# A change to a kernel

A Trainium2 kernel in raw Bass. Each change is traced through the code before it is run; then its result is given, and at the end why.

## The inputs

From the reference program:

~~~python
kernel_name = 'mk_seq_preln_d1_jaxref_r4_1ec1fd'
~~~

The reference program's inputs, by name, type and shape:

~~~text
L0_attn_u: float32 [2, 4096, 256]
L0_attn_W_in: float32 [4640, 256]
L0_attn_conv_w: float32 [4352, 4]
L0_attn_conv_b: float32 [4352]
L0_attn_z_bias: float32 [256]
L0_attn_D: float32 [32]
L0_attn_W_out: float32 [256, 256]
L0_ffn_weight: float32 [256, 256]
L0_ffn_bias: float32 [256]
L0_ffn_delta_w: float32 [256, 8]
L0_ffn_delta_act: float32 [1]
~~~

## The kernel

This version passes the check below. Parts that the changes do not touch are left out, as marked.

~~~python
from contextlib import ExitStack
import concourse.bass as bass
from concourse import mybir
ALU = mybir.AluOpType
ACT = mybir.ActivationFunctionType
F32, F16, BF16, I32 = mybir.dt.float32, mybir.dt.float16, mybir.dt.bfloat16, mybir.dt.int32
AX = mybir.AxisListType
P = 128
D = 256
KT = D // P
NH = 32
HD = D // NH
# ... lines 13 to 16 left out
NSUB = T // P
# ... lines 18 to 37 left out
class Steps:
    def __init__(self, sem, names, lead=0):
        self.sem, self.names, self.lead = sem, names.split(), lead
    def after(self, name, turn):
        return (turn + self.lead) * len(self.names) + self.names.index(name) + 1
    def turns(self, n):
        return (n + self.lead) * len(self.names)
class Dmas:
    def __init__(self, sem):
        self.sem = sem
    def done(self, n):
        return n * 16 + 16
def build(nc, u, w_in, conv_w, conv_b, z_bias, d_skip, w_out, f_w, f_b, f_dw, f_da, constf, constb, out):
    NB, L, _ = u.shape
    BPB = L // T
    NBLK = NB * BPB
    NG = NBLK * NP
    u_v = u.rearrange("b (n s p) d -> (b n) p s d", p=P, s=NSUB)
    out_v = out.rearrange("b (n h s p) d -> (b n) h p s d", p=P, s=NSUB // 2, h=2)
    with ExitStack() as ctx:
        def sb(name, shape, dt=F32):
            return ctx.enter_context(nc.sbuf_tensor(name, shape, dt))
        def sem(name):
            return ctx.enter_context(nc.semaphore(name))
        cs_d = nc.dram_tensor("cs_d", [NBLK, NH, 3, T], BF16).ap()
        ecs_d = nc.dram_tensor("ecs_d", [NBLK, NH, T], F32).ap()
        yd_d = nc.dram_tensor("yd_d", [NBLK, D, T], F32).ap()
        yo_d = nc.dram_tensor("yo_d", [NBLK, NP, P, P], F32).ap()
# ... lines 66 to 107 left out
        XRB = sb("XRB", [P, 2, 2 * D])
# ... lines 109 to 121 left out
        XR = [XRB[:, 0, :], XRB[:, 1, :]]
# ... lines 123 to 141 left out
        psN3 = psN.rearrange("n (a c) -> n a c", c=CS)
        psGb = psG.bitcast(BF16)[:, 0:512]
        ld_const, ld_fb, ld_rc = sem("ld_const"), sem("ld_fb"), sem("ld_rc")
# ... lines 145 to 151 stand in the diff
        w_dve = Steps(sem("w_dve"), "max floor expo scale undo par")
        w_act = Steps(sem("w_act"), "scaled")
        t_pe = Steps(sem("t_pe"), "t")
        t_act = Steps(sem("t_act"), "high", lead=2)
        t_dve = Steps(sem("t_dve"), "low", lead=2)
        o_dve = Steps(sem("o_dve"), "wout amax floor expo inv step inv2 xs clip bits clamp up q wq wq2 wq3 "
                                    "p1 r1 p2 r2 p3")
        r_dve = Steps(sem("r_dve"), "b1 s1 b2 s2 b3")
        o_act = Steps(sem("o_act"), "tanh down up")
        o_pe = Steps(sem("o_pe"), "wout wq")
        l_dve = Steps(sem("l_dve"), "stats aggr eps norm0 norm1")
        l_pool = Steps(sem("l_pool"), "rstd")
        a_pe = Steps(sem("a_pe"), "ut0 ut1 a wdt d0 xt z0 z1")
        a_act = Steps(sem("a_act"), "uh0 uh1 abs e ln wd ecs wdt d0 xd z0 z1 ez lz sig", lead=1)
        a_dve = Steps(sem("a_dve"), "ul0 ul1 halo relu dt cs tail p1 r1 p2 r2 p3 dm", lead=1)
        a_pool = Steps(sem("a_pool"), "xw0 xw gz", lead=1)
        h_pe = Steps(sem("h_pe"), "xt d0", lead=1)
        h_act = Steps(sem("h_act"), "xd d0", lead=1)
        h_pool = Steps(sem("h_pool"), "xw0 xw xs", lead=1)
        f_pe = Steps(sem("f_pe"), "b c", lead=3)
        f_act = Steps(sem("f_act"), "b3 b2 c3 c2", lead=3)
        f_dve = Steps(sem("f_dve"), "b0 b1 c0 c1", lead=3)
        f_pool = Steps(sem("f_pool"), "b c", lead=3)
        b_pe = Steps(sem("b_pe"), "t s n d", lead=2)
        b_act = Steps(sem("b_act"), "btk lm", lead=2)
        b_dve = Steps(sem("b_dve"), "carry scan", lead=2)
# ... lines 178 to 186 stand in the diff
        blk = ctx.enter_context(nc.Block())
        N_CONST = 8 + 2 * NSUB + 3
        N_RC = 8
        def at(i):
            return bass.ds(i, 1)
        def conv_turn(b, v, last):
            return b * (NP + 1) + (v if v < 14 or last and v < 10 else v - 1) - (1 if last and v > 10 else 0)
        def first_block(b):
            return isinstance(b, int) and b == 0
        def pair_turn(b, j, last=False):
            return conv_turn(b, FRONT.index(j), last)
        def run_blocks(engine, body):
            body(0, 0, c=False, tail=False)
            body(1, 1, tail=False)
            if UNROLLED:
                for b in range(2, NBLK - 2):
                    body(b, b % 2)
            else:
                with engine.Fori(0, (NBLK - 4) // 2) as k:
                    for p in range(2):
                        body(k * 2 + 2 + p, p)
            body(NBLK - 2, 0, ln=False)
# ... lines 209 to 215 stand in the diff
                sync.dma_start(LNU[:, :, :], u_v[b]).then_inc(ld_u, 16)
            def load_weights(c):
                if c >= 2:
# ... lines 219 to 254 left out
            def load_rows(b, j, g):
                e = j % 2
                if j == 0:
                    sync.wait_ge(st_cs.sem, st_cs.done((b + 1) * CS_DMAS))
# ... lines 259 to 264 left out
            def store_y(b, j, g):
# ... lines 266 to 268 left out
                sync.dma_start(yd_d[b][rows].rearrange("r (c l) -> c r l", l=Q), YSB[e][:, 0:Q]
                               ).then_inc(st_y[e].sem, 16)
                sync.dma_start(yo_d[b][j], YSB[e][:, Q:3 * Q]).then_inc(st_y[e].sem, 16)
            def store_sums(b):
                sync.wait_ge(a_dve.sem, a_dve.after("p3", b))
                for s in range(NSUB):
                    sync.dma_start(cs_d[b][:, :, s * P:(s + 1) * P], CSP[s * NH:(s + 1) * NH, :, :]
                                   ).then_inc(st_cs.sem, 16)
                sync.wait_ge(a_act.sem, a_act.after("ecs", b))
                sync.dma_start(ecs_d[b].rearrange("h (s t) -> s h t", s=NSUB), AB[:, 6, :]).then_inc(st_cs.sem, 16)
            def load_c(b):
                for e in range(2):
                    sync.wait_ge(st_y[e].sem, st_y[e].done((b + 1) * (NP // 2 * YST_DMAS)))
# ... lines 282 to 285 left out
                for half in range(2):
                    cols = slice(half * HT, (half + 1) * HT)
                    for ct in range(2):
                        pairs = yo_d[b].rearrange("j (s r) t -> s j r t", s=NSUB)[:, ct * (NP // 2):(ct + 1) * (NP // 2)]
                        for s in range(2):
                            sync.dma_start(YO[half][:, ct, s * P:(s + 1) * P],
                                           pairs[half * 2 + s, :, 0:16, :]).then_inc(ld_y, 16)
                    sync.dma_start(YD[half], yd_d[b].rearrange("(c p) t -> p c t", p=P)[:, :, cols]).then_inc(ld_y, 16)
                sync.wait_ge(c_dve.sem, c_dve.after("res1", b - 1))
# ... lines 295 to 301 stand in the diff
                    if v >= 2 and FRONT[v - 2] not in ("X", "Z"):
                        store_y(b, FRONT[v - 2], g0 + FRONT[v - 2])
                    if v < 2 and c:
                        store_y(b - 1, NP - 2 + v, g0 - 2 + v)
                    if FRONT[v] not in ("X", "Z") and not (FRONT[v] == NP - 1 and not a):
                        j = FRONT[v] + 1
                        load_rows(b if j < NP else b + 1, j % NP, g0 + j)
                    if v == 2 and c:
# ... lines 310 to 321 stand in the diff
            sync.dma_start(IDB[:, :], constb[:, 0:P]).then_inc(ld_const, 16)
            sync.dma_start(ONESB[:, :], constb[0:3, 640:768]).then_inc(ld_const, 16)
            sync.dma_start(FDA[:, :], f_da.rearrange("(a b) -> a b", a=1).broadcast_to([P, 1])).then_inc(ld_const, 16)
# ... lines 325 to 350 left out
            for i in range(3):
                sync.dma_start(FBP[i:i + 1, :], FBS[:, i, :]).then_inc(ld_fb, 16)
            run_blocks(sync, body)
# ... lines 354 to 363 stand in the diff
            return ap.rearrange("p (h t) -> p h t", h=2)
        def tap(tile, k):
            return tile[:, :, k + 1:k + 1 + HT]
        @blk.vector
        def _(dve):
# ... lines 369 to 374 left out
            for steps in (t_dve, a_dve, b_dve, m_dve, c_dve):
# ... lines 376 to 393 left out
            def l_norm(b, half):
                dve.wait_ge(l_pool.sem, l_pool.after("rstd", b))
                for s in (half * 2, half * 2 + 1):
# ... lines 397 to 447 left out
            def scan(b, j, g):
                if j == 0:
                    dve.wait_ge(a_act.sem, a_act.after("d0", b))
                if j == NP // 2:
                    dve.wait_ge(h_act.sem, h_act.after("d0", b))
# ... lines 453 to 463 left out
            def a_low(b, p, i):
# ... lines 465 to 467 left out
                v_.scalar_tensor_tensor(UT[p][:, :, 1, cols], split(psG, HT), U_SCALE, UT[p][:, :, 0, cols],
                                        ALU.mult, ALU.subtract).then_inc(a_dve.sem, 1)
            def a_halo(b, p):
                v_.tensor_scalar(UT[p][:, :, :, 0:HALO], UT[1 - p][:, :, :, T:T + HALO], keep[:, at(b * NP)], None,
                                 ALU.mult).then_inc(a_dve.sem, 1)
            def a_then(b):
                def then(ins, name):
                    ins.then_inc(a_dve.sem, 1)
                    dve.wait_ge(a_dve.sem, a_dve.after(name, b))
                return then
            def a_relu(b):
                dve.wait_ge(a_act.sem, a_act.after("abs", b))
                v_.tensor_scalar(AB[:, 0, :], psG[:, 0:P], UNDO[:, 4:5], 0.0, ALU.mult, ALU.max).then_inc(a_dve.sem, 1)
            def a_sums(b):
                then = a_then(b)
                dve.wait_ge(a_act.sem, a_act.after("ln", b))
                dve.wait_ge(a_dve.sem, a_dve.after("relu", b))
# ... lines 485 to 487 left out
                v_.tensor_tensor(split(AB[:, 7, :], Q), cs[:, :, Q - 1:Q].broadcast_to([P, 2, Q]), cs, ALU.subtract
                                 ).then_inc(a_dve.sem, 1)
            def a_parts(b):
                then = a_then(b)
                dve.wait_ge(st_cs.sem, st_cs.done(b * CS_DMAS))
# ... lines 493 to 496 left out
                v_.tensor_copy(CSP[:, 2, :], AB[:, 4, :]).then_inc(a_dve.sem, 1)
            def a_chunks(b):
                dve.wait_ge(a_act.sem, a_act.after("ecs", b))
                dve.wait_ge(h_pe.sem, h_pe.after("d0", b - 1))
                ends = split(AB[:, 6, :], Q)[:, :, Q - 1].unsqueeze(1).broadcast_to([P, NP * NSUB, 2])
                v_.tensor_tensor(DM[:, :, :, :].rearrange("h j s c -> h (j s) c"), ends,
                                 MK4[:, :, :].rearrange("h j s -> h (j s)").unsqueeze(2).broadcast_to([P, NP * NSUB, 2]),
                                 ALU.mult).then_inc(a_dve.sem, 1)
            def c_then(b):
                def then(ins, name):
                    ins.then_inc(c_dve.sem, 1)
                    dve.wait_ge(c_dve.sem, c_dve.after(name, b))
# ... lines 509 to 515 stand in the diff
            def c_stats(b, i):
                dve.wait_ge(c_dve.sem, c_dve.after(f"res{i}", b))
                for s in range(2):
                    k = v_.bn_stats(STC[:, i, s, :], XR[i][:, s * D:(s + 1) * D])
                k.then_inc(c_dve.sem, 1)
            def c_sums(b, i):
                dve.wait_ge(c_dve.sem, c_dve.after(f"stats{i}", b))
                for s in range(2):
                    k = v_.bn_aggr(MVC[:, i, s, :], STC[:, i, s, :])
                k.then_inc(c_dve.sem, 1)
                dve.wait_ge(c_dve.sem, c_dve.after(f"aggr{i}", b))
                v_.tensor_scalar(VEC[:, i, :], MVC[:, i, :, 1], EPS, None, ALU.add).then_inc(c_dve.sem, 1)
# ... lines 528 to 538 left out
            def round_bits(then, x):
                then(v_.tensor_scalar(QM[:, :].bitcast(I32), QX[:, :].bitcast(I32), EXPONENT, None, ALU.bitwise_and),
                     "bits" + x)
            def round_clamp(then, x):
                then(v_.tensor_scalar(QM[:, :], QM[:, :], 1.0, 4.0, ALU.max, ALU.min), "clamp" + x)
            def round_up(then, x):
                then(v_.scalar_tensor_tensor(QX[:, :], QM[:, :], MAGIC, QX[:, :], ALU.mult, ALU.add), "up" + x)
            def round_down(then, x):
                then(v_.scalar_tensor_tensor(QX[:, :], QM[:, :], -MAGIC, QX[:, :], ALU.mult, ALU.add), "q" + x)
            def c_norm(b, i):
                dve.wait_ge(c_pool.sem, c_pool.after(f"rstd{i}", b))
                for s in range(2):
                    cols = slice(s * D, (s + 1) * D)
                    k = v_.tensor_scalar(QX[:, cols], XR[i][:, cols], MVC[:, i, s, 0:1], RSTDC[:, i, s:s + 1],
                                         ALU.subtract, ALU.mult)
                k.then_inc(c_dve.sem, 1)
                dve.wait_ge(c_dve.sem, c_dve.after(f"norm{i}", b))
                exponents(c_then(b), str(i), QX[:, :])
            def c_scale(b, i):
                c_then(b)(v_.scalar_tensor_tensor(split(QX[:, :]), split(QX[:, :]), FS[:, 2, 2 * NQB:2 * NQB + 1],
                                                  q_inv.unsqueeze(2).broadcast_to([P, 2 * NQB, QB]),
                                                  ALU.mult, ALU.mult), f"xs{i}")
                clipped(c_then(b), str(i))
            def c_quantised(b, i):
                dve.wait_ge(c_dve.sem, c_dve.after(f"q{i}", b))
                if i:
                    dve.wait_ge(c_pe.sem, c_pe.after("xqt0", b))
                else:
                    dve.wait_ge(c_pe.sem, c_pe.after("xqt1", b - 1))
                v_.tensor_tensor(split(XQ[:, :]), split(QX[:, :]),
                                 q_step.unsqueeze(2).broadcast_to([P, 2 * NQB, QB]), ALU.mult).then_inc(c_dve.sem, 1)
            def c_out(b, i):
                dve.wait_ge(c_pe.sem, c_pe.after(f"ffn{i}", b))
                v_.tensor_tensor(XR[i], psG, XR[i], ALU.add).then_inc(c_dve.sem, 1)
# ... lines 573 to 584 left out
            def o_round():
                round_bits(o_then, "")
                round_clamp(o_then, "")
                round_up(o_then, "")
# ... lines 589 to 612 left out
            def body(b, p, a=True, c=True, tail=True, ln=True):
                g0 = b * NP
                for v in range(SLOTS):
# ... lines 616 to 619 left out
                    tv = conv_turn(b, v, not a)
# ... lines 621 to 624 left out
                        conv_first(tv, 0, front, BC[front % 2][:, 0, :])
                    if v == 0 and a:
# ... lines 627 to 652 stand in the diff
                        masked(gb)
                    if front == "X":
                        if a:
                            conv_first(tv, 1, W_X, XC[1 - p][:, 1, :])
# ... lines 657 to 701 stand in the diff
                        o_round()
                    if v == 16 and not c:
# ... lines 704 to 715 left out
            v_.memset(UT[0][:, :, :, 0:HALO], 0.0).then_inc(a_dve.sem, 1)
            w_scales(1, 8)
            a_relu(0)
# ... lines 719 to 739 left out
            bias_parts()
            carry(0, 0)
# ... lines 742 to 747 stand in the diff
            c_quantised(NBLK - 2, 1)
            c_out(NBLK - 2, 1)
            t = NBLK - 1
            c_res(t, 0)
            c_stats(t, 0)
            c_sums(t, 0)
# ... lines 754 to 770 stand in the diff
            c_quantised(t, 1)
            c_out(t, 1)
        @blk.gpsimd
        def _(pool):
# ... lines 775 to 779 left out
            pool.sem_inc(f_pool.sem, f_pool.turns(-1))
            pool.wait_ge(zeroed, 2)
            def add_taps(tv, tile, dst):
                name = "bc"[tile]
                pool.wait_ge(f_dve.sem, f_dve.after(name + "1", tv))
                g_.tensor_tensor(dst, dst, TAP[tile][:, :], ALU.add).then_inc(f_pool.sem, 1)
            def root(dst, src, steps):
                g_.tensor_tensor(dst, src, POW[:, 0:src.shape[1]], ALU.pow).then_inc(steps.sem, 1)
            def weighted(ct, half, p):
                rows = slice(half * Q, (half + 1) * Q)
# ... lines 790 to 792 left out
                return g_.tensor_tensor(w[:, :, heads, half:16:2], x[:, :, heads, half * 16:half * 16 + HD],
# ... lines 794 to 800 left out
            def a_weighted(b, p):
                if not first_block(b):
                    pool.wait_ge(b_pe.sem, b_pe.after("n", b * NP - NP // 2 - 1))
                pool.wait_ge(a_act.sem, a_act.after("xd", b))
                weigh_halves(a_pool, b, p, 0)
            def h_weighted(b, p):
                pool.wait_ge(b_pe.sem, b_pe.after("n", b * NP - 1))
                pool.wait_ge(h_act.sem, h_act.after("xd", b))
                weigh_halves(h_pool, b, p, 1)
            def h_skip(b, p, ct):
                if ct == 0:
                    pool.wait_ge(h_pe.sem, h_pe.after("xt", b))
# ... lines 813 to 821 left out
            def c_step(b, name, p, i):
                cols = slice(i * HT, (i + 1) * HT)
                if name == "yo":
                    pool.wait_ge(ld_y, (b + 1) * (Y_DMAS * 16))
                    ins = g_.tensor_tensor(YO[i], YO[i], ECS[:, :, cols], ALU.mult)
                elif name == "yd":
                    pool.wait_ge(c_pool.sem, c_pool.after(f"yo{i}", b))
                    ins = g_.tensor_tensor(YO[i], YO[i], YD[i], ALU.add)
                elif name == "yx":
                    pool.wait_ge(h_pool.sem, h_pool.after("xs", b))
                    pool.wait_ge(c_pool.sem, c_pool.after(f"yd{i}", b))
                    ins = g_.tensor_tensor(YO[i], YO[i], XC[p][:, :, cols], ALU.add)
                else:
                    pool.wait_ge(a_pool.sem, a_pool.after("gz", b))
                    pool.wait_ge(c_pool.sem, c_pool.after(f"yx{i}", b))
                    ins = g_.tensor_tensor(YO[i], YO[i], GZ[p][:, :, cols], ALU.mult)
                ins.then_inc(c_pool.sem, 1)
            def c_root(b, i):
                pool.wait_ge(c_dve.sem, c_dve.after(f"eps{i}", b))
# ... lines 841 to 844 left out
            def body(b, p, a=True, c=True, tail=True, ln=True):
                for v in range(SLOTS):
                    front = FRONT[v]
                    tv = conv_turn(b, v, not a)
# ... lines 849 to 851 left out
                    elif front != "Z":
                        add_taps(tv, 0, BC[front % 2][:, 0, :])
# ... lines 854 to 874 stand in the diff
                        if a:
# ... lines 876 to 889 stand in the diff
                        h_skip(b, p, 1)
                    if v == 16 and a:
# ... lines 892 to 896 left out
            pool.wait_ge(f_pool.sem, f_pool.after("c", -1))
# ... lines 898 to 902 left out
            for i in range(2):
                for name in ("yo", "yd", "yx", "gate"):
                    c_step(NBLK - 1, name, 1, i)
            for i in range(2):
                c_root(NBLK - 1, i)
        @blk.scalar
        def _(act):
# ... lines 910 to 917 left out
            for steps in (t_act, a_act, h_act, b_act, y_act, c_act):
# ... lines 919 to 942 left out
            def conv_next(tv, tile, pair):
# ... lines 944 to 946 left out
                act.wait_ge(f_pool.sem, f_pool.after(name, tv - 1))
# ... lines 948 to 956 left out
            def outputs(j, g, n):
                e = j % 2
                act.wait_ge(st_y[e].sem, st_y[e].done(n))
# ... lines 960 to 968 left out
            def a_logs(b):
                act.wait_ge(a_act.sem, a_act.after("abs", b))
# ... lines 971 to 973 left out
            def a_decays(b):
                act.wait_ge(a_dve.sem, a_dve.after("tail", b))
                a_.activation(AB[:, 8, :], AB[:, 7, :], ACT.Exp).then_inc(a_act.sem, 1)
                act.wait_ge(st_cs.sem, st_cs.done(b * CS_DMAS))
                a_.activation(AB[:, 6, :], AB[:, 5, :], ACT.Exp).then_inc(a_act.sem, 1)
            def a_weights(b, p):
                if not first_block(b):
                    act.wait_ge(h_pool.sem, h_pool.after("xw", b - 2))
                act.wait_ge(a_pe.sem, a_pe.after("wdt", b))
                a_.activation(WDT[p][:, :, :].rearrange("p s h -> p (s h)"), psG[:, 0:P], ACT.Copy
                              ).then_inc(a_act.sem, 1)
# ... lines 985 to 988 left out
            def token_rows(ct):
                heads = slice(ct * (NH // 2), (ct + 1) * (NH // 2))
                for half in range(2):
                    rows = slice(half * Q, (half + 1) * Q)
                    x = XD[rows, :, :].rearrange("p s (h w) -> p s h w", w=32)
                    i = a_.activation(x[:, :, heads, half * 16:half * 16 + HD],
                                      psG[rows, :].rearrange("p (s h q) -> p s h q", s=NSUB, q=HD), ACT.Copy)
                return i
            def a_rows(b):
                if not first_block(b):
                    act.wait_ge(b_dve.sem, b_dve.after("scan", b * NP - NP // 2 - 1))
                act.wait_ge(a_pe.sem, a_pe.after("d0", b))
                decay_rows(0).then_inc(a_act.sem, 1)
            def a_tokens(b):
                if not first_block(b):
# ... lines 1004 to 1007 left out
            def h_tokens(b):
                act.wait_ge(y_pe.sem, y_pe.after("y", b * NP - 1))
                act.wait_ge(h_pool.sem, h_pool.after("xw", b - 1))
                act.wait_ge(h_pe.sem, h_pe.after("xt", b))
                token_rows(1).then_inc(h_act.sem, 1)
            def h_rows(b):
                act.wait_ge(b_dve.sem, b_dve.after("scan", b * NP - 1))
                act.wait_ge(h_pe.sem, h_pe.after("d0", b))
                decay_rows(1).then_inc(h_act.sem, 1)
# ... lines 1017 to 1038 left out
            def body(b, p, a=True, c=True, tail=True, ln=True):
                g0 = b * NP
                for v in range(SLOTS):
# ... lines 1042 to 1048 left out
                    tv = conv_turn(b, v, not a)
# ... lines 1050 to 1069 left out
                    if v == 1 and a:
                        a_high(b + 1, 1 - p, 1)
                    if v == 2 and a:
# ... lines 1073 to 1087 stand in the diff
                    if v == 15 and a:
                        a_exp(b + 1, 1 - p)
                    if front == "X":
# ... lines 1091 to 1104 left out
                    if v == 6 and a:
                        a_weights(b + 1, 1 - p)
# ... lines 1107 to 1121 left out
            a_decays(0)
            for i in range(3, 7):
                w_high(i)
            a_weights(0, 0)
# ... lines 1126 to 1146 left out
            c_tokens(NBLK - 2, 1)
            c_tokens(NBLK - 1, 0)
            c_tokens(NBLK - 1, 1)
        @blk.tensor
        def _(pe):
# ... lines 1152 to 1154 left out
            for steps in (h_pe, b_pe, y_pe, c_pe):
# ... lines 1156 to 1176 left out
            def project(ps_tile, w, p):
                for half in range(2):
                    i = products(ps_tile[:, half, 0:HALO + HT], w, UT[p], slice(half * HT, half * HT + HALO + HT))
                return i
            def project_z(ps_tile, w, p):
                for half in range(2):
                    i = products(ps_tile[:, half, 0:HT], w, UT[p], slice(half * HT + HALO, half * HT + HALO + HT))
                return i
            def tokens(tv, e, g):
                pe.wait_ge(f_pool.sem, f_pool.after("b", tv))
# ... lines 1187 to 1204 left out
            def decays(e, h):
                pe.wait_ge(ld_rows[e], (h + 1) * (ROW_DMAS * 16))
                out_t = psT.rearrange("p (h s l) -> p s h l", h=2, l=Q)
                for sub in range(NSUB):
                    for half in range(2):
                        c8 = sub * 2 + half
                        i = mm(out_t[half * Q:(half + 1) * Q, sub], RS[e][:, c8, :],
                               RM[e][:, c8, :].rearrange("r (h l) -> r h l", h=2), start=True, stop=True)
                i.then_inc(b_pe.sem, 1)
            def scores(tv, e, g):
                pe.wait_ge(f_pool.sem, f_pool.after("c", tv))
                pe.wait_ge(y_act.sem, y_act.after("ysb", g - 1))
                for sub in range(NSUB):
                    for half in range(2):
                        for h in range(2):
                            t = sub * P + half * Q
                            i = mm(psS[half * Q:(half + 1) * Q, h, sub * Q:(sub + 1) * Q],
# ... lines 1222 to 1224 left out
            def outputs(b, j, g):
                e = j % 2
                if j == 0:
                    pe.wait_ge(a_act.sem, a_act.after("xd", b))
                if j == NP // 2:
                    pe.wait_ge(h_act.sem, h_act.after("xd", b))
                pe.wait_ge(y_act.sem, y_act.after("ysb", g - 1))
                pe.wait_ge(m_dve.sem, m_dve.after("m", g))
                for half in range(2):
                    for sub in range(NSUB):
                        t = sub * P + half * Q
                        mm(psY[sub * 32:sub * 32 + 16, Q + half * Q:2 * Q + half * Q], SCR[:, j, :, 2 * sub + half],
# ... lines 1237 to 1243 left out
            def u_transpose(b, i):
                pe.wait_ge(l_dve.sem, l_dve.after("norm1" if i else "norm0", b))
# ... lines 1246 to 1250 left out
            def a_project(b, p):
                pe.wait_ge(a_act.sem, a_act.after("uh1", b))
                pe.wait_ge(a_dve.sem, a_dve.after("ul1", b))
# ... lines 1254 to 1257 left out
            def a_weights(b):
                pe.wait_ge(a_act.sem, a_act.after("wd", b))
                transpose(psG[:, 0:P], AB[:, 8, :]).then_inc(a_pe.sem, 1)
# ... lines 1261 to 1264 left out
            def a_rows(b):
                pe.wait_ge(a_dve.sem, a_dve.after("dm", b))
                decay_ends(0, a_pe)
            def h_rows(b):
                decay_ends(1, h_pe)
            def x_transpose(p, ct, steps):
                for s in range(NSUB):
                    i = transpose(psG[:, s * P:(s + 1) * P], XC[p][:, ct, s * P:(s + 1) * P])
                i.then_inc(steps.sem, 1)
            def c_project(b, i):
                pe.wait_ge(c_pool.sem, c_pool.after(f"gate{i}", b))
# ... lines 1276 to 1280 left out
            def c_transpose(b, i):
                pe.wait_ge(c_dve.sem, c_dve.after(f"xq{i}", b))
                for k in range(2 * KT):
                    x = transpose(psGb[:, k * P:(k + 1) * P], XQ[:, k * P:(k + 1) * P], IDB[:, :])
                x.then_inc(c_pe.sem, 1)
            def c_linear(b, i):
                pe.wait_ge(c_act.sem, c_act.after(f"xqt{i}", b))
                for s in range(2):
                    dst = psG[:, s * D:(s + 1) * D]
                    mm(dst, ONESB[:, :], FBP[:, :], start=True, stop=False)
                    for k in range(KT):
                        for part in range(3):
                            x = mm(dst, XQT[:, s * KT + k, :], WQT[:, k, part, :], start=False,
                                   stop=k == KT - 1 and part == 2)
                x.then_inc(c_pe.sem, 1)
            def body(b, p, a=True, c=True, tail=True, ln=True):
                g0 = b * NP
                def first(v):
                    if v == 0 and a:
                        if tail:
                            pe.wait_ge(c_dve.sem, c_dve.after("out0", b - 2))
                        elif c:
                            pe.wait_ge(o_dve.sem, o_dve.after("p3", 0))
                        else:
                            pe.wait_ge(a_act.sem, a_act.after("xd", b))
                        u_transpose(b + 1, 0)
                    if v == 1 and a:
                        pe.wait_ge(a_act.sem, a_act.after("uh0", b + 1))
                        pe.wait_ge(a_dve.sem, a_dve.after("ul0", b + 1))
# ... lines 1310 to 1339 stand in the diff
                            for ct in range(2):
                                i = transpose(psG[:, ct * D + k * P:ct * D + (k + 1) * P],
# ... lines 1342 to 1376 stand in the diff
                        for ot in range(2):
                            for k in range(KT):
                                i = transpose(psG[:, k * D + ot * P:k * D + (ot + 1) * P],
                                              QX[:, ot * D + k * P:ot * D + (k + 1) * P])
                        i.then_inc(o_pe.sem, 1)
                for v in range(SLOTS):
# ... lines 1383 to 1389 left out
                    tv = conv_turn(b, v, not a)
# ... lines 1391 to 1394 left out
                    elif front == "X":
                        if a:
                            pe.wait_ge(f_dve.sem, f_dve.after("b1", tv - 1))
                            pe.wait_ge(a_dve.sem, a_dve.after("halo", b + 1))
                            project(psB, WALL[:, W_X, 0], 1 - p).then_inc(f_pe.sem, 1)
                    else:
                        pe.wait_ge(f_dve.sem, f_dve.after("b1", tv - 1))
                        if v == 0:
                            pe.wait_ge(a_dve.sem, a_dve.after("halo", b))
# ... lines 1404 to 1436 left out
            pe.wait_ge(a_dve.sem, a_dve.after("ul0", 0))
# ... lines 1438 to 1440 left out
            pe.wait_ge(a_dve.sem, a_dve.after("halo", 0))
# ... lines 1442 to 1445 left out
            pe.wait_ge(a_act.sem, a_act.after("abs", 0))
            pe.wait_ge(a_dve.sem, a_dve.after("relu", 0))
            a_weights(0)
            pe.wait_ge(a_act.sem, a_act.after("wdt", 0))
            a_rows(0)
            pe.wait_ge(a_act.sem, a_act.after("d0", 0))
            pe.wait_ge(f_pool.sem, f_pool.after("b", -1))
            x_transpose(0, 0, a_pe)
# ... lines 1454 to 1465 left out
            last = NBLK - 1
# ... lines 1467 to 1471 left out
            pe.wait_ge(c_dve.sem, c_dve.after("out0", last - 1))
            c_transpose(last - 1, 1)
            outputs(last, NP - 1, NG - 1)
            c_linear(last - 1, 1)
            pe.wait_ge(c_dve.sem, c_dve.after("out1", last - 1))
            c_project(last, 0)
            pe.wait_ge(c_dve.sem, c_dve.after("res0", last))
            c_project(last, 1)
            pe.wait_ge(c_dve.sem, c_dve.after("res1", last))
            c_transpose(last, 0)
            c_linear(last, 0)
            pe.wait_ge(c_dve.sem, c_dve.after("out0", last))
# ... lines 1484 to 1528 left out
~~~

## The check

Each version is built for the chip and then run in the instruction-level simulator with its race detector on. The run must end, and the outputs must be finite and agree with the reference within bounds. A version can fail by a data race, a semaphore race, a deadlock, NaN or inf, wrong values, a read of memory that it has not written, or a refusal by the build. The simulator fills memory that was never written with NaN and refuses most reads of bytes that still belong to an earlier tile. The race detector takes semaphore waits and drains, with what follows from them, as order. Queue order serves between TensorE's matmuls and transposes, except in the row-tile case below; on another engine it does not order a compute instruction's write after an earlier compute instruction's read, whatever the distance. It also counts as data races, when nothing orders them, two engines on one PSUM bank and 32-partition quadrant, reads included; two matmuls from different row tiles of one tiling mode into one bank and quadrant; and two Pool instructions in which different Q7 cores both read or both write the same 16 partitions, the cores being counted from each operand's start partition. A wait on an engine's compute instruction covers its earlier compute instructions. Most reads of SBUF or PSUM bytes last written under another tensor's name are refused, padding included.

## Change 1, to the kernel above

~~~diff
--- before.py
+++ after.py
@@ -145,7 +145,8 @@
         ld_w, ld_cw = [sem("ld_w0"), sem("ld_w1")], sem("ld_cw")
         ld_u, ld_uc, ld_y = sem("ld_u"), sem("ld_uc"), sem("ld_y")
         ld_rows = [sem("ld_rows0"), sem("ld_rows1")]
-        st_cs, st_out = Dmas(sem("st_cs")), Dmas(sem("st_out"))
+        st_cs = Dmas(sem("st_cs"))
+        st_out = [Dmas(sem("st_out0")), Dmas(sem("st_out1"))]
         st_y = [Dmas(sem("st_y0")), Dmas(sem("st_y1"))]
         ROW_DMAS, Y_DMAS, CS_DMAS, YST_DMAS = 2, 12, 5, 2
         zeroed = sem("zeroed")
@@ -178,9 +179,9 @@
         m_dve = Steps(sem("m_dve"), "m", lead=2)
         y_pe = Steps(sem("y_pe"), "y", lead=2)
         y_act = Steps(sem("y_act"), "ysb", lead=2)
-        c_dve = Steps(sem("c_dve"), "res0 stats0 aggr0 eps0 res1 norm0 amax0 floor0 expo0 inv0 step0 xs0 clip0 "
-                                    "bits0 clamp0 up0 q0 stats1 xq0 aggr1 eps1 norm1 amax1 floor1 expo1 inv1 step1 "
-                                    "xs1 clip1 bits1 out0 clamp1 up1 q1 xq1 out1", lead=1)
+        c_dve = Steps(sem("c_dve"), "res0 stats0 aggr0 eps0 res1 norm0 amax0 floor0 expo0 inv0 step0 xs0 clip0 stats1 "
+                                    "bits0 clamp0 up0 q0 xq0 aggr1 eps1 norm1 amax1 floor1 expo1 inv1 step1 "
+                                    "out0 xs1 clip1 bits1 clamp1 up1 q1 xq1 out1", lead=1)
         c_act = Steps(sem("c_act"), "xqt0 xqt1", lead=1)
         c_pe = Steps(sem("c_pe"), "wot0 wot1 xqt0 ffn0 xqt1 ffn1", lead=1)
         c_pool = Steps(sem("c_pool"), "yo0 yd0 yx0 gate0 yo1 yd1 yx1 gate1 rstd0 rstd1", lead=1)
@@ -209,7 +210,7 @@
             body(NBLK - 1, 1, a=False, ln=False)
         @blk.sync
         def _(sync):
-            for dmas in (st_out, st_cs, *st_y):
+            for dmas in (*st_out, st_cs, *st_y):
                 sync.sem_inc(dmas.sem, dmas.done(0))
             def load_u(b):
                 sync.wait_ge(a_pe.sem, a_pe.after("ut1", b - 1))
@@ -295,7 +296,7 @@
                 sync.dma_start(UC, u_v[b]).then_inc(ld_uc, 16)
             def store_c(b, half):
                 sync.wait_ge(c_dve.sem, c_dve.after(f"out{half}", b))
-                sync.dma_start(out_v[b][half], XR[half].rearrange("p (s d) -> p s d", s=2)).then_inc(st_out.sem, 16)
+                sync.dma_start(out_v[b][half], XR[half].rearrange("p (s d) -> p s d", s=2)).then_inc(st_out[half].sem, 16)
             def body(b, p, a=True, c=True, tail=True, ln=True):
                 g0 = b * NP
                 for v in range(SLOTS):
@@ -310,12 +311,12 @@
                         load_c(b - 1)
                     if v == 2 and ln:
                         load_u(b + 2)
-                    if v == 5 and a:
+                    if v == 0 and tail:
+                        store_c(b - 2, 0)
+                    if v == 6 and a:
                         store_sums(b + 1)
-                    if v == 5 and tail:
+                    if v == 9 and tail:
                         store_c(b - 2, 1)
-                    if v == 17 and c:
-                        store_c(b - 1, 0)
             sync.dma_start(LNU[:, :, :], u_v[0]).then_inc(ld_u, 16)
             load_weights(0)
             sync.dma_start(CF[:, :], constf).then_inc(ld_const, 16)
@@ -354,10 +355,12 @@
             store_y(NBLK - 1, NP - 2, NG - 2)
             store_y(NBLK - 1, NP - 1, NG - 1)
             load_c(NBLK - 1)
+            store_c(NBLK - 2, 0)
             store_c(NBLK - 2, 1)
             store_c(NBLK - 1, 0)
             store_c(NBLK - 1, 1)
-            sync.wait_ge(st_out.sem, st_out.done(NBLK * 2))
+            for half in range(2):
+                sync.wait_ge(st_out[half].sem, st_out[half].done(NBLK))
         def split(ap, q=QB):
             return ap.rearrange("p (n q) -> p n q", q=q)
         def halves(ap):
@@ -509,7 +512,7 @@
                 return then
             def c_res(b, i):
                 dve.wait_ge(ld_uc, (b + 1) * 16)
-                dve.wait_ge(st_out.sem, st_out.done(b * 2 - 1 + i) if i else st_out.done(b * 2 - 1))
+                dve.wait_ge(st_out[i].sem, st_out[i].done(b))
                 dve.wait_ge(c_pe.sem, c_pe.after(f"wot{i}", b))
                 v_.tensor_tensor(XR[i], psG, UC[:, 2 * i:2 * i + 2, :].rearrange("p s d -> p (s d)"), ALU.add
                                  ).then_inc(c_dve.sem, 1)
@@ -627,26 +630,28 @@
                         a_low(b + 1, 1 - p, 0)
                     if v == 1 and a:
                         a_low(b + 1, 1 - p, 1)
+                    if v == 2 and a:
+                        a_relu(b + 1)
                     if v == 3 and a:
                         a_sums(b + 1)
-                    if v == 5 and tail:
+                    if v == 8 and tail:
                         c_out(b - 2, 1)
-                    if v == 7 and c:
+                    if v == 10 and c:
                         c_res(b - 1, 0)
-                    if v == 9 and c:
+                    if v == 11 and c:
+                        c_stats(b - 1, 0)
+                        c_sums(b - 1, 0)
                         c_res(b - 1, 1)
-                    if v == 8 and c:
-                        c_stats(b - 1, 0)
-                    if v == 11 and c:
+                    if v == 13 and c:
                         c_scale(b - 1, 0)
-                    if v == 13 and c:
+                    if v == 14 and c:
                         c_stats(b - 1, 1)
-                    if v == 14 and c:
+                        round_bits(c_then(b - 1), "0")
+                        round_clamp(c_then(b - 1), "0")
+                    if v == 15 and c:
                         c_sums(b - 1, 1)
-                    if v == 15 and c:
-                        c_norm(b - 1, 1)
-                    if v == 16 and c:
-                        c_scale(b - 1, 1)
+                    if v == 17 and c:
+                        c_out(b - 1, 0)
                     if has_back:
                         scan(bb, back, gb)
                         carry((back + 1) % NP, gb + 1)
@@ -657,45 +662,41 @@
                     elif front != "Z":
                         conv_first(tv, 1, front, BC[front % 2][:, 1, :])
                     if v == 0 and tail:
-                        round_clamp(c_then(b - 2), "1")
-                        round_up(c_then(b - 2), "1")
+                        c_scale(b - 2, 1)
                     if v == 1 and a:
                         a_halo(b + 1, 1 - p)
                     if v == 1 and tail:
+                        round_bits(c_then(b - 2), "1")
+                        round_clamp(c_then(b - 2), "1")
+                    if v == 2 and tail:
+                        round_up(c_then(b - 2), "1")
+                    if v == 3 and tail:
                         round_down(c_then(b - 2), "1")
-                    if v == 2 and tail:
-                        c_quantised(b - 2, 1)
-                    if v == 2 and a:
-                        a_relu(b + 1)
                     if v == 4 and a:
                         a_parts(b + 1)
                     if v == 5 and a:
                         a_chunks(b + 1)
-                    if v == 5 and ln:
+                    if v == 5 and tail:
+                        c_quantised(b - 2, 1)
+                    if v == 6 and ln:
                         l_begin(b + 2)
                         l_stats(b + 2, (0, 1))
-                    if v == 6 and ln:
+                    if v == 7 and ln:
                         l_stats(b + 2, (2, 3))
+                    if v == 8 and ln:
                         l_sums(b + 2)
-                    if v == 8 and c:
-                        c_sums(b - 1, 0)
-                    if v == 8 and ln:
+                    if v == 9 and ln:
                         l_norm(b + 2, 0)
-                    if v == 9 and ln:
+                    if v == 10 and ln:
                         l_norm(b + 2, 1)
-                    if v == 10 and c:
+                    if v == 12 and c:
                         c_norm(b - 1, 0)
-                    if v == 11 and c:
-                        round_bits(c_then(b - 1), "0")
-                        round_clamp(c_then(b - 1), "0")
-                    if v == 12 and c:
+                    if v == 14 and c:
                         round_up(c_then(b - 1), "0")
                         round_down(c_then(b - 1), "0")
-                    if v == 13 and c:
                         c_quantised(b - 1, 0)
-                    if v == 17 and c:
-                        round_bits(c_then(b - 1), "1")
-                        c_out(b - 1, 0)
+                    if v == 16 and c:
+                        c_norm(b - 1, 1)
                     if v == 7 and not c:
                         o_scale()
                     if v == 11 and not c:
@@ -742,6 +743,8 @@
             run_blocks(dve, body)
             scan(NBLK - 1, NP - 1, NG - 1)
             masked(NG - 1)
+            c_scale(NBLK - 2, 1)
+            round_bits(c_then(NBLK - 2), "1")
             round_clamp(c_then(NBLK - 2), "1")
             round_up(c_then(NBLK - 2), "1")
             round_down(c_then(NBLK - 2), "1")
@@ -754,17 +757,17 @@
             c_res(t, 1)
             c_norm(t, 0)
             c_scale(t, 0)
+            c_stats(t, 1)
             round_bits(c_then(t), "0")
             round_clamp(c_then(t), "0")
             round_up(c_then(t), "0")
             round_down(c_then(t), "0")
-            c_stats(t, 1)
             c_quantised(t, 0)
             c_sums(t, 1)
             c_norm(t, 1)
+            c_out(t, 0)
             c_scale(t, 1)
             round_bits(c_then(t), "1")
-            c_out(t, 0)
             round_clamp(c_then(t), "1")
             round_up(c_then(t), "1")
             round_down(c_then(t), "1")
@@ -854,21 +857,21 @@
                     if v == 4:
                         pool.wait_ge(f_pool.sem, f_pool.after("b", tv))
                         h_weighted(b, p)
-                    if v == 5 and c:
+                    if v == 6 and c:
                         c_step(b - 1, "yd", 1 - p, 0)
-                    if v == 6 and c:
+                    if v == 7 and c:
                         c_step(b - 1, "gate", 1 - p, 0)
-                    if v == 7 and ln:
+                    if v == 8 and c:
+                        c_step(b - 1, "yd", 1 - p, 1)
+                    if v == 9 and ln:
                         l_root(b + 2)
-                    if v == 7 and c:
-                        c_step(b - 1, "yo", 1 - p, 1)
-                    if v == 8 and c:
-                        c_step(b - 1, "yx", 1 - p, 1)
                     if v == 9 and c:
+                        c_step(b - 1, "gate", 1 - p, 1)
+                    if v == 12 and c:
                         c_root(b - 1, 0)
-                    if v == 15 and c:
+                    if v == 16 and c:
                         c_root(b - 1, 1)
-                    if v == 13 and a:
+                    if v == 15 and a:
                         pool.wait_ge(f_pool.sem, f_pool.after("b", tv))
                         a_weighted(b + 1, 1 - p)
                     if front == "X":
@@ -876,14 +879,14 @@
                             add_taps(tv, 1, XC[1 - p][:, 1, :])
                     elif front != "Z":
                         add_taps(tv, 1, BC[front % 2][:, 1, :])
-                    if v == 4 and c:
+                    if v == 5 and c:
                         c_step(b - 1, "yo", 1 - p, 0)
-                    if v == 5 and c:
+                    if v == 6 and c:
                         c_step(b - 1, "yx", 1 - p, 0)
                     if v == 7 and c:
-                        c_step(b - 1, "yd", 1 - p, 1)
+                        c_step(b - 1, "yo", 1 - p, 1)
                     if v == 8 and c:
-                        c_step(b - 1, "gate", 1 - p, 1)
+                        c_step(b - 1, "yx", 1 - p, 1)
                     if v == 10:
                         h_skip(b, p, 0)
                     if v == 11:
@@ -1073,15 +1076,15 @@
                         a_abs(b + 1)
                     if v == 3:
                         h_tokens(b)
-                    if v == 4 and tail:
+                    if v == 4:
+                        h_rows(b)
+                    if v == 5 and a:
+                        a_decays(b + 1)
+                    if v == 7 and tail:
                         c_tokens(b - 2, 1)
-                    if v == 4 and a:
-                        a_decays(b + 1)
-                    if v == 6:
-                        h_rows(b)
-                    if v == 10 and a:
+                    if v == 12 and a:
                         a_rows(b + 1)
-                    if v == 12 and a:
+                    if v == 13 and a:
                         a_tokens(b + 1)
                     if v == 15 and c:
                         c_tokens(b - 1, 0)
@@ -1310,30 +1313,47 @@
                         u_transpose(b + 1, 1)
                     if v == 2 and a:
                         a_project(b + 1, 1 - p)
-                    if v == 6 and a:
-                        pe.wait_ge(h_act.sem, h_act.after("d0", b))
-                        a_weights(b + 1)
-                    if v == 7 and c:
+                    if v == 3:
                         if a:
+                            pe.wait_ge(a_act.sem, a_act.after("abs", b + 1))
+                            pe.wait_ge(a_dve.sem, a_dve.after("relu", b + 1))
+                        else:
+                            pe.wait_ge(c_dve.sem, c_dve.after("out0", b - 2))
+                        pe.wait_ge(f_pool.sem, f_pool.after("c", -1 if first_block(b) else conv_turn(b - 1, 10, False)))
+                        x_transpose(p, 1, h_pe)
+                    if v == 4:
+                        pe.wait_ge(h_act.sem, h_act.after("xd", b))
+                        h_rows(b)
+                    if v == 9 and c:
+                        if tail:
+                            pe.wait_ge(c_dve.sem, c_dve.after("out1", b - 2))
+                        else:
                             pe.wait_ge(a_act.sem, a_act.after("wdt", b + 1))
-                        else:
-                            pe.wait_ge(h_act.sem, h_act.after("d0", b))
-                        if not tail:
                             pe.wait_ge(o_dve.sem, o_dve.after("p3", 0))
                         c_project(b - 1, 0)
-                    if v == 9 and c:
+                    if v == 11 and c:
                         pe.wait_ge(c_dve.sem, c_dve.after("res0", b - 1))
                         c_project(b - 1, 1)
-                    if v == 10 and a:
+                    if v == 12 and a:
                         if c:
                             pe.wait_ge(c_dve.sem, c_dve.after("res1", b - 1))
                         else:
                             pe.wait_ge(o_dve.sem, o_dve.after("wout", 0))
                         a_rows(b + 1)
-                    if v == 12 and a:
+                    if v == 13 and a:
                         pe.wait_ge(a_act.sem, a_act.after("d0", b + 1))
                         pe.wait_ge(f_pool.sem, f_pool.after("b", conv_turn(b, 10, False)))
                         x_transpose(1 - p, 0, a_pe)
+                    if v == 15 and c:
+                        if a:
+                            pe.wait_ge(a_act.sem, a_act.after("xd", b + 1))
+                        else:
+                            pe.wait_ge(c_dve.sem, c_dve.after("res1", b - 1))
+                        c_transpose(b - 1, 0)
+                    if v == 16 and c:
+                        if not tail:
+                            pe.wait_ge(ld_fb, 48)
+                        c_linear(b - 1, 0)
                     if v == 7 and not c:
                         pe.wait_ge(a_act.sem, a_act.after("wdt", b + 1))
                         for k in range(KT):
@@ -1342,35 +1362,17 @@
                                               WO[:, k, ct * P:(ct + 1) * P])
                         i.then_inc(o_pe.sem, 1)
                 def second(v):
-                    if v == 2:
+                    if v == 5 and a:
+                        pe.wait_ge(h_act.sem, h_act.after("d0", b))
+                        a_weights(b + 1)
+                    if v == 6 and tail:
                         if a:
-                            pe.wait_ge(a_act.sem, a_act.after("abs", b + 1))
-                            pe.wait_ge(a_dve.sem, a_dve.after("relu", b + 1))
+                            pe.wait_ge(a_act.sem, a_act.after("wdt", b + 1))
                         else:
-                            pe.wait_ge(c_dve.sem, c_dve.after("out0", b - 2))
-                        pe.wait_ge(f_pool.sem, f_pool.after("c", -1 if first_block(b) else conv_turn(b - 1, 10, False)))
-                        x_transpose(p, 1, h_pe)
-                    if v == 3 and tail:
-                        pe.wait_ge(h_act.sem, h_act.after("xd", b))
+                            pe.wait_ge(h_act.sem, h_act.after("d0", b))
                         c_transpose(b - 2, 1)
-                    if v == 4 and tail:
+                    if v == 7 and tail:
                         c_linear(b - 2, 1)
-                    if v == 5:
-                        if tail:
-                            pe.wait_ge(c_dve.sem, c_dve.after("out1", b - 2))
-                        else:
-                            pe.wait_ge(h_act.sem, h_act.after("xd", b))
-                        h_rows(b)
-                    if v == 14 and c:
-                        if a:
-                            pe.wait_ge(a_act.sem, a_act.after("xd", b + 1))
-                        else:
-                            pe.wait_ge(c_dve.sem, c_dve.after("res1", b - 1))
-                        c_transpose(b - 1, 0)
-                    if v == 15 and c:
-                        if not tail:
-                            pe.wait_ge(ld_fb, 48)
-                        c_linear(b - 1, 0)
                     if v == 14 and not c:
                         pe.wait_ge(a_act.sem, a_act.after("xd", b + 1))
                         pe.wait_ge(o_dve.sem, o_dve.after("wq3", 0))
~~~

### Trace

1. Hunks in order.
   - `st_out` splits into two `Dmas`, one per XR half.
   - `c_dve` is renumbered: `stats1` before `bits0`, `out0` before `xs1`.
   - Sync seeds both halves and `store_c` uses `st_out[half]`. Stores move to v0 (half 0) and v9 (half 1), `store_sums` to v6; the epilogue gains `store_c(NBLK-2,0)` and a wait per half.
   - `c_res` waits on its own half.
   - DVE slots move (psG, XR, QX, XQ, STC), `a_relu` moves to first-v2, and the epilogue is reordered.
   - Pool slots move (YO, GZ, XC, weighted rows at v15).
   - ACT slots move (psG, XD, XQT).
   - PE psG users move between `first` and `second`.

2. Does issue order match the new `c_dve` names? DVE issues:
   - v10 res0
   - v11 stats0 aggr0 eps0 res1
   - v12 norm0, amax0 to step0
   - v13 xs0 clip0
   - v14 stats1 bits0 clamp0, then up0 q0 xq0
   - v15 aggr1 eps1
   - v16 norm1 to step1
   - v17 out0
   - next body: v0 xs1 clip1, v1 bits1 clamp1, v2 up1, v3 q1, v5 xq1, v8 out1

   This is the list exactly, and v8 precedes the next res0 at v10. The epilogue resumes NBLK-2 at xs1, then runs t: res0 stats0 aggr0 eps0 res1 norm0.. xs0 clip0 stats1 bits0.. xq0 aggr1 eps1 norm1.. out0 xs1. It matches as well.

3. Output semaphores. Each starts at `done(0)` = 16. `c_res(0,i)` waits for 16. `c_res(b,i)` waits for `done(b)` = 16b+16, which is the seed plus the stores of blocks 0..b-1. In body b, half 0 of b-2 is stored at v0 and half 1 at v9; `c_res(b-1,·)` runs at v10 and v11 and needs stores through b-2. Last body: NBLK-3 is stored in the loop, and the epilogue stores both halves of NBLK-2 and NBLK-1, giving 16·NBLK+16. Each semaphore has at most one store in flight before its XR half is rewritten, except that the epilogue's stores wait on out0/out1, which themselves follow `c_res`'s wait. The counts close.

4. psG is one bank that TensorE, ACT and DVE share. A middle body on PE:
   - first0: waits out0(b-2), ut0. first1: waits uh0, ul0, ut1. first2: `a_project` waits uh1, ul1.
   - first3: waits abs, relu, then h xt. first4: waits h xd, then h d0. second5: waits h d0, then wdt.
   - second6: waits wdt(b+1), `c_transpose(b-2,1)`. second7: `c_linear` waits xqt1.
   - first9: waits out1(b-2), wot0. first11: waits res0, wot1. first12: waits res1, d0. first13: waits d0, xt.
   - first15: waits xd, xqt0. first16: ffn0, read by out0 at v17.

   Every producer waits for the last reader. `c_pe` goes wot0 wot1 xqt0 ffn0 xqt1 ffn1, its declared order.

5. Edge bodies. b=0: first7 waits wdt for the WO transpose, and first12 waits `wout`. b=1 (no tail): first9 waits wdt(b+1) and o `p3`, the last reader of psG being wdt. b=NBLK-1 (a=False): first3 waits out0(b-2), second6 waits h d0, and first15 waits res1(b-1). The psG chain remains whole.

6. Can `a_relu` at first-v2 deadlock? It waits on abs, which ACT issues at v2 beside `a_high(b+1,1-p,1)` at v1. `a_low` at DVE first-v1 reads `UT[p][:, :, 0, cols]`, which that `a_high` writes, so the same cross-engine position is already used. PE issues `a_project` in first2 after ul1 (DVE v1). No cycle is printed. `a_dve` order ul1, halo (second1), relu (first2), dt.. (v3) holds.

7. ACT order. `h_act`: xd v3, d0 v4. `a_act`: wd ecs v5, wdt v6, d0 v12, xd v13, then the Z work at or after v14. `conv_turn` repeats 13 at v14, so Z is slot 14. `a_rows(b+1)` waits for scan b·16+7, done near v8. `a_chunks` at DVE second5 waits for ecs from ACT v5, which needs tail from DVE v3 and the st_cs count. This closes without a cycle.

8. Pool order. second5 yo0, v6 yd0 then yx0, v7 gate0 then yo1, v8 yd1 then yx1, v9 gate1, v12 rstd0, v16 rstd1: the declared order. `l_root` at v9 waits for eps from DVE second8, and `l_norm` follows at second9. `c_norm(·,0)` at second12 needs v12's root, fed by eps0 at v11; likewise at v16. `a_weighted` at v15 still precedes the visible v16 block; the gz line is left out.

9. Pool cores. `a_weighted` uses a row half starting at partition 64, so different Q7 cores serve those partitions. The Trainium skill (GPSIMD engine reference) says consecutive Pool instructions are no barrier between cores. The call keeps `pool.wait_ge(f_pool.sem, f_pool.after("b", tv))` with tv=17b+14 at v15, issued just before it. It covers all earlier Pool work, since no other instruction lies between. What follows is `add_taps(tv, 1, ...)`, as after v4. `weigh_halves` itself is left out.

10. DVE write after read on QX. norm1 overwrites QX after xq0 read it. `c_norm` waits rstd1, whose root waited eps1, which comes after xq0. norm0 is covered through eps0, later than xq1 of the previous block. XQ: xq1 waits xqt0 of its block, and xq0 waits xqt1 of the previous one. `c_out(·,0)` rewriting XR[0] follows norm0 through xq0, xqt0, ffn0.

11. GZ: gate1(b-1) now reads at v9, and ACT refills that parity from v14. PE's wot1 waited gate1, and ACT's v12 `a_rows` waits on a later PE instruction. Ordered. DM: `a_chunks(b+1)` waits h_pe d0(b), issued at first4.

12. XC: yx1(b-1) reads XC[1-p] at Pool second8, now after `add_taps` c of turn 8. DVE writes the same tile at v10 through `conv_first(..., W_X, ...)`. With ln, second9's `l_norm` waits rstd, issued after yx1, which closes it. Body NBLK-2 has a=True and ln=False, so that edge is absent. There the order can come from the convolution chain: ACT's printed wait `f_pool.after(name, tv - 1)`, at tv=10 turn 9, is behind yx1. PE's `tokens` also waits on `f_pool` b of its turn. Whether `conv_first` or the X projection follows either one lies in omitted lines. The printed lines show no race, but this is the thinnest margin.

13. Sync queue: v0 `store_c(b-2,0)` waits out0 from the previous v17, v9 waits out1 from v8, and v6 `store_sums` waits p3 (v4) and ecs (v5). No engine needs a later Sync item to produce these. In the epilogue `load_c` precedes the NBLK-2 stores; its UC wait is res1(NBLK-2), already issued in the last body.

14. Weighing: counts, name orders and the psG chain agree in the first, middle and last bodies. The riskiest new access is yx1's later read of XC in body NBLK-2, probably closed by the turn-9 `f_pool` waits. In the other full bodies `l_norm`'s rstd wait closes it for DVE's write. The forecast is a pass, with a data race as the remaining risk.

Verdict before the run: it passes the check (chance of passing: 75 in 100).

### Result

The version passed the check. It also gave the right result on a Trainium2 chip.

## Why change 1 passed

A near version failed with a semaphore race:

~~~text
SemaphoreRace: DVE (I-7823) waits for semaphore $112 st_out >= 480, which can be met by SP (I-2137) (incremented it to 480) and also by SP (I-2139) (incremented it to 496): on hardware the wait may pass after either.
~~~

From that version to this one:

~~~diff
--- before.py
+++ after.py
@@ -146,5 +146,6 @@
         ld_u, ld_uc, ld_y = sem("ld_u"), sem("ld_uc"), sem("ld_y")
         ld_rows = [sem("ld_rows0"), sem("ld_rows1")]
-        st_cs, st_out = Dmas(sem("st_cs")), Dmas(sem("st_out"))
+        st_cs = Dmas(sem("st_cs"))
+        st_out = [Dmas(sem("st_out0")), Dmas(sem("st_out1"))]
         st_y = [Dmas(sem("st_y0")), Dmas(sem("st_y1"))]
         ROW_DMAS, Y_DMAS, CS_DMAS, YST_DMAS = 2, 12, 5, 2
@@ -210,5 +211,5 @@
         @blk.sync
         def _(sync):
-            for dmas in (st_out, st_cs, *st_y):
+            for dmas in (*st_out, st_cs, *st_y):
                 sync.sem_inc(dmas.sem, dmas.done(0))
             def load_u(b):
@@ -296,5 +297,5 @@
             def store_c(b, half):
                 sync.wait_ge(c_dve.sem, c_dve.after(f"out{half}", b))
-                sync.dma_start(out_v[b][half], XR[half].rearrange("p (s d) -> p s d", s=2)).then_inc(st_out.sem, 16)
+                sync.dma_start(out_v[b][half], XR[half].rearrange("p (s d) -> p s d", s=2)).then_inc(st_out[half].sem, 16)
             def body(b, p, a=True, c=True, tail=True, ln=True):
                 g0 = b * NP
@@ -359,5 +360,6 @@
             store_c(NBLK - 1, 0)
             store_c(NBLK - 1, 1)
-            sync.wait_ge(st_out.sem, st_out.done(NBLK * 2))
+            for half in range(2):
+                sync.wait_ge(st_out[half].sem, st_out[half].done(NBLK))
         def split(ap, q=QB):
             return ap.rearrange("p (n q) -> p n q", q=q)
@@ -511,5 +513,5 @@
             def c_res(b, i):
                 dve.wait_ge(ld_uc, (b + 1) * 16)
-                dve.wait_ge(st_out.sem, st_out.done(b * 2 - 1 + i) if i else st_out.done(b * 2 - 1))
+                dve.wait_ge(st_out[i].sem, st_out[i].done(b))
                 dve.wait_ge(c_pe.sem, c_pe.after(f"wot{i}", b))
                 v_.tensor_tensor(XR[i], psG, UC[:, 2 * i:2 * i + 2, :].rearrange("p s d -> p (s d)"), ALU.add
~~~

The easiest place to break was the completion count that `c_res` reads before it overwrites an XR half.

In the near version both halves shared `st_out`. `c_res(b, 0)` waited for `st_out.done(b * 2 - 1)` = 32b, so 480 is b = 15. With the seed at 16, block 14's half 0 store brings the count to 480 and its half 1 store to 496. The message names exactly these. The close ids I-2137 and I-2139 likely mark the adjacent epilogue calls `store_c(NBLK - 2, 0)` and `store_c(NBLK - 2, 1)`.

The deciding rule is in the message and in the Trainium skill's DMA page: DMAs in flight on one semaphore do not finish in issue order, so their partial increments can together fill a count.

Now `dve.wait_ge(st_out[i].sem, st_out[i].done(b))` counts one half only. The next store on that half waits for `out{half}` of block b, which follows this `c_res`. The earlier store has therefore landed before the next increment can begin.

The kernel before the change also shared `st_out`, but issued half 0 at v17 and half 1 at v5 of the following body. No printed wait on `st_out` orders their completions.

The trace in hindsight. The forecast was right. Step 3 decided it: it counts `done(b)` = 16b+16 for each half and notes that the stores wait on out0/out1, "which themselves follow `c_res`'s wait". The trace never asked what the old shared count would do with the moved stores, and step 14 ranked the XC read as riskiest instead. Step 12 left XC in body NBLK-2 to omitted lines, and step 9 left out `weigh_halves`; the pass settles both for the simulator's race check only.

To carry over. When DMA stores are moved so that two on one semaphore can be in flight before an intermediate count is awaited, check that each increment which an awaited count leaves out is ordered after the wait, or after the increments that the wait counts. One semaphore per buffer half, with the next store ordered after the wait, gives that.
